# A change to a kernel

A Trainium2 kernel in raw Bass. Each change is traced through the code before it is run; then its result is given, and at the end why.

## The inputs

The reference program's inputs, by name, type and shape:

~~~text
x: float32 [16, 512, 384]
adj: float32 [16, 512, 512]
L0_gnn_Wq: float32 [384, 384]
L0_gnn_bq: float32 [384]
L0_gnn_Wk: float32 [384, 384]
L0_gnn_bk: float32 [384]
L0_gnn_Wv: float32 [384, 384]
L0_gnn_bv: float32 [384]
L0_gnn_beta: float32 []
L1_gnn_Wq: float32 [384, 384]
L1_gnn_Wk: float32 [384, 384]
L1_gnn_Wv: float32 [384, 384]
L1_gnn_bv: float32 [384]
L1_gnn_Wo: float32 [384, 384]
L1_gnn_bo: float32 [384]
~~~

## The kernel

This version passes the check below.

~~~python
from contextlib import ExitStack
import concourse.bass as bass
from concourse import mybir
F32 = mybir.dt.float32
F32R = mybir.dt.float32r
ACT = mybir.ActivationFunctionType
ALU = mybir.AluOpType
AX = mybir.AxisListType
B, N, D, H = 16, 512, 384, 12
HD = D // H
P = 128
NT = N // P
DT = D // P
HC = P // HD
STEPS = DT
TILES = HC * NT
UNITS = 2 * NT
KS = 3 * HD
RING = 4
TRING = 3
SCORE_UNITS = [range(0, 3), range(3, 6), range(6, 9), range(9, 12), range(12, 15), range(15, 16), (), ()]
EXP_UNITS = [(), (), range(0, 3), range(3, 6), range(6, 9), range(9, 12), range(12, 14), range(14, 16)]
HEAD_UNITS = [next(u for u, r in enumerate(SCORE_UNITS) if NT * j + NT - 1 in r) for j in range(HC)]
def per_graph(layer):
    kinds = {"scores": H * NT, "qk": 2 * DT, "hT": DT, "v": NT, "post": NT}
    return {**kinds, "zero": DT, "spread": DT} if layer else kinds
def chunk_ahead(c, n):
    return (c + n) // DT, (c + n) % DT
def extras(c, u, layer):
    d1, a1 = chunk_ahead(c, 1)
    d2, a2 = chunk_ahead(c, 2)
    out = [("scores", d1, a1 * TILES + n) for n in SCORE_UNITS[u]]
    out += [("shift", d1, a1 * HC + j) for j in range(HC) if HEAD_UNITS[j] == u]
    if u < 2:
        out += [("qk", d2, 2 * a2 + u)]
    if u == 5 and layer:
        out += [("zero", d2, a2)]
    if u == 6 and layer:
        out += [("spread", 0, c)]
    if c == 0:
        out += {3: [("stats", 1, 0)], 5: [("relu", 1, 0), ("post", -1, 0), ("post", -1, 1)], 6: [("post", -1, 2), ("post", -1, 3)],
                7: [("hT", 1, i) for i in range(DT)]}.get(u, [])
    if c == 0 and u >= 4:
        out += [("bias", 1, u - 4)]
    if c > 0 and u in (4, 6):
        out += [("v", 1, 2 * (c - 1) + (u - 4) // 2)]
    return out
def late(c, u, layer):
    before = extras(c, u - 1, layer) if u else extras(c - 1, UNITS - 1, layer) if c else []
    assert not (u == UNITS - 1 and c == STEPS - 1 and [x for x in extras(c, u, layer) if x[0] in per_graph(layer)])
    return [x for x in before if x[0] in per_graph(layer) and x[0] != "scores"]
def opening(layer):
    zero = [[("zero", 1, a)] if layer else [] for a in range(2)]
    out = [("stats", 1, 0), ("relu", 1, 0)] + [("hT", 1, i) for i in range(DT)]
    out += [("qk", 1, 0), ("qk", 1, 1)] + zero[0] + [("bias", 1, i) for i in range(NT)] + [("v", 1, i) for i in range(NT)]
    out += [("qk", 1, 2), ("qk", 1, 3)] + zero[1]
    for j in range(HC):
        out += [("scores", 1, j * NT + t) for t in range(NT)] + [("shift", 1, j)]
    return out
def closing():
    return [("post", -1, i) for i in range(NT)]
def runs(part, d):
    return not (part == "first" and d < 0 or part == "last" and d > 0)
class Ring:
    def __init__(self, layer):
        kinds = per_graph(layer)
        body = [i for c in range(STEPS) for u in range(UNITS) for i in extras(c, u, layer) if i[0] in kinds]
        self.slot, self.before = {}, {}
        last = [None] * RING
        for part, graph in (("opening", -1), ("first", 0), ("middle", 1), ("middle again", 2), ("last", 3), ("closing", 4)):
            items = {"opening": opening(layer), "closing": closing()}.get(part, body)
            for at, (kind, d, i) in enumerate(x for x in items if x[0] in kinds):
                if not runs(part, d):
                    continue
                s = at % RING
                p = last[s]
                self.slot[part, kind, d, i] = s
                self.before[part, kind, d, i] = None if p is None else (p[0], p[1] - graph, p[2])
                last[s] = (kind, graph + d, i)
        for (part, *item), s in self.slot.items():
            if part == "middle again":
                assert self.slot["middle", *item] == s
                assert self.before["middle", *item] == self.before[part, *item]
def layer_program(nc, layer, x_in, adj, wq, wk, wv, wo, bq, bk, bv, bo, beta, x_out, mem):
    scale = float(HD) ** -0.5 if layer == 0 else float(D) ** -0.5
    masked = -(2.0 ** 56)
    ring = Ring(layer)
    kinds = per_graph(layer)
    m = mem
    with ExitStack() as ctx:
        def sem(name):
            return ctx.enter_context(nc.semaphore(f"{name}_{layer}"))
        weights_in, x_loaded, adj_loaded = sem("weights_in"), sem("x_loaded"), sem("adj_loaded")
        res_loaded, x_stored = sem("res_loaded"), sem("x_stored")
        stacked = (sem("stacked_q"), sem("stacked_k"))
        const_set, ident_cleared, beta_done = sem("const_set"), sem("ident_cleared"), sem("beta_done")
        ready = {k: sem(f"{k}_ready") for k in kinds}
        probT_ready, pv_done = sem("probT_ready"), sem("pv_done")
        done = {k: sem(f"{k}_done") for k in kinds}
        shift_step, shift_done, exp_done = sem("shift_step"), sem("shift_done"), sem("exp_done")
        den_done, recip_done = sem("den_done"), sem("recip_done")
        probT_act, probT_dve, hi_done, ksum_done, o_done = (
            sem("probT_act"), sem("probT_dve"), sem("hi_done"), sem("ksum_done"), sem("o_done"))
        stats_done, mv_done, rstd_step, h_done = sem("stats_done"), sem("mv_done"), sem("rstd_step"), sem("h_done")
        mask_done, bias_done, biassum_done = sem("mask_done"), sem("bias_done"), sem("biassum_done")
        res_done = sem("res_done")
        block = ctx.enter_context(nc.Block())
        STACK_DMAS = 3 * HC
        WEIGHTS = 6 if layer else 7
        def nth(kind, b, i):
            return kinds[kind] * b + i + 1
        def bodies(eng, body):
            body("first", 0, 0)
            with eng.Fori(0, (B - 2) // 2) as pair:
                body("middle", pair * 2 + 1, 1)
                body("middle", pair * 2 + 2, 0)
            body("last", B - 1, (B - 1) % 2)
        def slab(par, a, d=0):
            return (par + d + a) % 2
        @block.sync
        def _(sp):
            for dst, src in ((m.wq, wq), (m.wk, wk), (m.wv, wv)) + (((m.wo, wo),) if layer else ()):
                sp.dma_start(dst[:], src.rearrange("(t p) n -> p t n", p=P)).then_inc(weights_in, 16)
            for dst, src in [(m.bvb, bv)] + ([(m.bob, bo)] if layer else []):
                sp.dma_start(dst[:], src.rearrange("(a n) -> a n", a=1).to_broadcast([P, D])).then_inc(weights_in, 16)
            if layer == 0:
                sp.dma_start(m.bq[:], bq).then_inc(weights_in, 16)
                sp.dma_start(m.bk[:], bk).then_inc(weights_in, 16)
                sp.dma_start(m.beta[:], beta.rearrange("(a n) -> a n", a=1).to_broadcast([P, 1])).then_inc(weights_in, 16)
            def stack(b, a, to, half):
                sp.wait_ge(done["qk"], nth("qk", b, 2 * a + half))
                dst = (m.qst, m.kst)[half][to]
                for j in range(HC):
                    for g, src in enumerate(((m.qhi, m.qhi, m.qlo), (m.khi, m.klo, m.khi))[half]):
                        sp.dma_start(dst[HD * g:HD * (g + 1), j, :].bitcast(F32),
                                     src[HD * j:HD * (j + 1), :].bitcast(F32)).then_inc(stacked[half], 16)
            def body(part, b, par):
                for c in range(STEPS):
                    for u in range(UNITS):
                        for kind, d, i in extras(c, u, layer):
                            if kind == "qk" and runs(part, d):
                                stack(b + d, i // 2, slab(par, i // 2, d), i % 2)
            for kind, d, i in opening(layer):
                if kind == "qk":
                    stack(0, i // 2, i // 2 % 2, i % 2)
            bodies(sp, body)
        @block.tensor
        def _(pe):
            def item(part, kind, d, i, b, par):
                g = b + d
                to = m.ring[:, ring.slot[part, kind, d, i], :]
                before = ring.before[part, kind, d, i]
                if before is not None:
                    k0, d0, i0 = before
                    pe.wait_ge(done[k0], nth(k0, b + d0, i0))
                if kind == "hT":
                    pe.wait_ge(h_done, NT * (g + 1))
                    for t in range(NT):
                        last = nc.tensor.transpose(to[:, P * t:P * (t + 1)], m.xin[:, t, P * i:P * (i + 1)], m.ident[:])
                if kind == "qk":
                    pe.wait_ge(done["hT"], nth("hT", g, DT - 1))
                    w, a = (m.wq, m.wk)[i % 2], i // 2
                    for t in range(DT):
                        last = nc.tensor.matmul(to, w[:, t, P * a:P * (a + 1)], m.hT[:, t, :], start=t == 0, stop=t == DT - 1)
                if kind == "v":
                    for t in range(DT):
                        last = nc.tensor.matmul(to[:, 0:D], m.hT[:, t, P * i:P * (i + 1)], m.wv[:, t, :], start=t == 0, stop=t == DT - 1)
                if kind == "scores":
                    a, j, t = i // TILES, i // NT % HC, i % NT
                    if i % TILES == 0:
                        for half in range(2):
                            pe.wait_ge(stacked[half], 16 * STACK_DMAS * (DT * g + a + 1))
                    at = slab(par, a, d)
                    last = nc.tensor.matmul(to, m.qst[at][0:KS, j, P * t:P * (t + 1)], m.kst[at][0:KS, j, :], start=True, stop=True)
                if kind == "zero":
                    pe.wait_ge(ksum_done, DT * g + i + 1)
                    for t in range(NT):
                        last = nc.tensor.matmul(to[:, HC * t:HC * (t + 1)], m.qhi[:, P * t:P * (t + 1)], m.ksum[:], start=True, stop=True)
                if kind == "spread":
                    pe.wait_ge(recip_done, DT * g + i + 1)
                    for t in range(NT):
                        for j in range(HC):
                            last = nc.tensor.matmul(to[HD * j:HD * (j + 1), P * t:P * (t + 1)],
                                                    m.recip[par][:, t, HC * i + j:HC * i + j + 1].to_broadcast([P, HD]),
                                                    m.ident[:], start=True, stop=True)
                if kind == "post":
                    if i == 0:
                        pe.wait_ge(o_done, DT * (g + 1))
                    for t in range(DT):
                        o = m.oT[:, t, P * i:P * (i + 1)]
                        if layer:
                            last = nc.tensor.matmul(to[:, 0:D], o, m.wo[:, t, :], start=t == 0, stop=t == DT - 1)
                        else:
                            last = nc.tensor.transpose(to[:, P * t:P * (t + 1)], o, m.ident[:])
                last.then_inc(ready[kind], 1)
            def pv(s, first, par, c, kt):
                pe.wait_ge(probT_act, UNITS * s + 2 * kt + 2)
                pe.wait_ge(probT_dve, UNITS * s + 2 * kt + 2)
                if kt == 0 and not first:
                    pe.wait_ge(o_done, s)
                for j in range(HC):
                    last = nc.tensor.matmul(m.psO[HD * j:HD * (j + 1), :], m.v[par][:, kt, P * c + HD * j:P * c + HD * (j + 1)],
                                            m.probT[:, kt % 2, j, :], start=kt == 0, stop=kt == NT - 1)
                last.then_inc(pv_done, 1)
            def body(part, b, par):
                for c in range(STEPS):
                    s = DT * b + c
                    opens = part == "first" and c == 0
                    if c == 0:
                        pe.wait_ge(done["v"], nth("v", b, NT - 1))
                    for u in range(UNITS):
                        kt, pair = u // 2, u % 2
                        for kind, d, i in extras(c, u, layer):
                            if kind == "scores" and runs(part, d):
                                item(part, kind, d, i, b, par)
                        for n in range(2):
                            j, use = 2 * pair + n, 2 * u + n
                            if kt == 0:
                                pe.wait_ge(exp_done, TILES * s + NT * (j + 1))
                            if not (opens and use < TRING):
                                pe.wait_ge((probT_dve, probT_act)[n], UNITS * s + u - 1 + n)
                            for t in range(NT):
                                last = nc.tensor.transpose(m.psT[:, (2 * UNITS * c + use) % TRING, P * t:P * (t + 1)],
                                                           m.prob[slab(par, c)][:, j, t, P * kt:P * (kt + 1)], m.ident[:])
                            last.then_inc(probT_ready, 1)
                        if u == 0 and not opens:
                            pv(s - 1, part == "first" and c == 1, par if c else 1 - par, (c - 1) % DT, NT - 1)
                        for kind, d, i in extras(c, u, layer):
                            if kind in kinds and kind != "scores" and runs(part, d):
                                item(part, kind, d, i, b, par)
                        if u in (2, 4, 6):
                            pv(s, opens, par, c, u // 2 - 1)
            pe.wait_ge(const_set, m.consts)
            pe.wait_ge(weights_in, 16 * WEIGHTS)
            for kind, d, i in opening(layer):
                if kind in kinds:
                    item("opening", kind, d, i, -1, 1)
            bodies(pe, body)
            pv(DT * B - 1, False, (B - 1) % 2, DT - 1, NT - 1)
            for kind, d, i in closing():
                item("closing", kind, d, i, B, B % 2)
        @block.vector
        def _(dve):
            def carry(u):
                nc.vector.memset(m.tick[:, u:u + 1], 0.0)
            def item(part, kind, d, i, b, par):
                g = b + d
                if kind in kinds:
                    frm = m.ring[:, ring.slot[part, kind, d, i], :]
                if kind == "scores":
                    a, j, t = i // TILES, i // NT % HC, i % NT
                    nc.vector.tensor_tensor_reduce(out=m.prob[slab(par, a, d)][:, j, t, :], in0=frm, in1=m.bias[(par + d) % 2][:, t, :],
                                                   scale=1.0, scalar=-3.0e38, op0=ALU.add, op1=ALU.max,
                                                   accum_out=m.max[:, t, j:j + 1]).then_inc(done["scores"], 1)
                if kind == "shift":
                    a, j = i // HC, i % HC
                    q = DT * g + a
                    dve.wait_ge(done["scores"], nth("scores", g, NT * i + NT - 1))
                    top, shift = m.max[:, :, j], m.shift[:, :, j]
                    if not (part == "opening"):
                        dve.wait_ge(exp_done, TILES * (q - 1) + NT * (j + 1))
                    if layer == 0:
                        nc.vector.tensor_scalar(shift, top, -scale, None, ALU.mult).then_inc(shift_done, 1)
                    else:
                        n = 2 * (HC * q + j)
                        nc.vector.tensor_scalar(m.topzero[:], top, 0.0, 1.0e30, ALU.is_equal, ALU.mult).then_inc(shift_step, 1)
                        dve.wait_ge(shift_step, n + 1)
                        nc.vector.scalar_tensor_tensor(out=m.mark[:], in0=m.rowsum[slab(par, a, d)][:, :, j], scalar=0.0, in1=m.topzero[:],
                                                       op0=ALU.is_equal, op1=ALU.mult).then_inc(shift_step, 1)
                        dve.wait_ge(shift_step, n + 2)
                        nc.vector.scalar_tensor_tensor(out=shift, in0=top, scalar=-scale, in1=m.mark[:],
                                                       op0=ALU.mult, op1=ALU.subtract).then_inc(shift_done, 1)
                if kind == "zero":
                    dve.wait_ge(ready["zero"], nth("zero", g, i))
                    if i == 0:
                        dve.wait_ge(biassum_done, g + 1)
                    nc.vector.tensor_tensor(m.rowsum[slab(par, i, d)][:], frm[:, 0:TILES].rearrange("p (t j) -> p t j", t=NT),
                                            m.biassum[(par + d) % 2][:].to_broadcast([P, NT, HC]), ALU.add).then_inc(done["zero"], 1)
                if kind == "qk":
                    a = i // 2
                    dve.wait_ge(hi_done, nth("qk", g, i))
                    hi, lo = ((m.qhi, m.qlo), (m.khi, m.klo))[i % 2]
                    b1 = (m.bq, m.bk)[i % 2][:, a:a + 1] if layer == 0 else 0.0
                    if layer and i % 2:
                        nc.vector.tensor_scalar(m.ksum[:], m.headmask[:], m.ksum1[:], None, ALU.mult).then_inc(ksum_done, 1)
                    nc.vector.scalar_tensor_tensor(out=lo[:], in0=frm, scalar=b1, in1=hi[:].bitcast(F32),
                                                   op0=ALU.add, op1=ALU.subtract).then_inc(done["qk"], 1)
                if kind == "v":
                    dve.wait_ge(ready["v"], nth("v", g, i))
                    nc.vector.tensor_tensor(m.v[(par + d) % 2][:, i, :], frm[:, 0:D], m.bvb[:], ALU.add).then_inc(done["v"], 1)
                if kind == "stats":
                    dve.wait_ge(x_loaded, 16 * (g + 1))
                    for t in range(NT):
                        nc.vector.bn_stats(m.stats[:, t, :], m.xin[:, t, :]).then_inc(stats_done, 1)
                    if part != "opening":
                        dve.wait_ge(h_done, NT * g)
                    dve.wait_ge(stats_done, NT * (g + 1))
                    carry(UNITS)
                    for t in range(NT):
                        nc.vector.bn_aggr(m.mv[:, t, :], m.stats[:, t, :]).then_inc(mv_done, 1)
                if kind == "bias":
                    bias = m.bias[(par + d) % 2][:, i, :]
                    n = NT * g + i
                    if i == 0:
                        dve.wait_ge(adj_loaded, 16 * (g + 1))
                    if layer == 0:
                        if not (part == "opening" and i == 0):
                            dve.wait_ge(bias_done, n)
                        nc.vector.tensor_scalar(m.mask[:], bias, 0.0, masked, ALU.is_le, ALU.mult).then_inc(mask_done, 1)
                        dve.wait_ge(mask_done, n + 1)
                        nc.vector.scalar_tensor_tensor(out=bias, in0=bias, scalar=m.betas[:], in1=m.mask[:],
                                                       op0=ALU.mult, op1=ALU.add).then_inc(bias_done, 1)
                    else:
                        nc.vector.tensor_scalar(bias, bias, 2.0 / scale, None, ALU.mult).then_inc(bias_done, 1)
                        if i == NT - 1:
                            dve.wait_ge(bias_done, n + 1)
                            nc.vector.tensor_reduce(m.biassum[(par + d) % 2][:], m.bias[(par + d) % 2][:], AX.X,
                                                    ALU.add).then_inc(biassum_done, 1)
                if kind == "post":
                    dve.wait_ge(ready["post"], nth("post", g, i))
                    if layer:
                        if i == 0:
                            dve.wait_ge(res_done, g + 1)
                        nc.vector.tensor_tensor(m.res[:, i, :], frm[:, 0:D], m.res[:, i, :], ALU.add).then_inc(done["post"], 1)
                    else:
                        dve.wait_ge(res_done, NT * g + i + 1)
                        nc.vector.tensor_tensor(m.onorm[:, i % 2, :].rearrange("p (h e) -> p h e", h=H),
                                                frm[:, 0:D].rearrange("p (h e) -> p h e", h=H),
                                                m.recip[(par + d) % 2][:, i, :].rearrange("p (h o) -> p h o", o=1).to_broadcast([P, H, HD]),
                                                ALU.mult).then_inc(done["post"], 1)
            def o_out(s, c):
                dve.wait_ge(pv_done, NT * (s + 1))
                dve.wait_ge(done["spread"], s + 1)
                nc.vector.tensor_tensor(m.oT[:, c, :], m.psO[:], m.rspread[:], ALU.mult).then_inc(o_done, 1)
            def body(part, b, par):
                for c in range(STEPS):
                    s = DT * b + c
                    opens = part == "first" and c == 0
                    for u in range(UNITS):
                        kt, pair = u // 2, u % 2
                        todo = [x for x in extras(c, u, layer) if runs(part, x[1])]
                        tiles = [x for x in todo if x[0] == "scores"]
                        if tiles:
                            _, d, i = tiles[-1]
                            if tiles[0][2] == 0:
                                dve.wait_ge(bias_done, NT * (b + d + 1))
                            dve.wait_ge(ready["scores"], nth("scores", b + d, i))
                            carry(u)
                        for kind, d, i in tiles + [x for x in late(c, u, layer) if runs(part, x[1])]:
                            item(part, kind, d, i, b, par)
                        if u == 0:
                            dve.wait_ge(exp_done, TILES * (s + 1))
                            if not opens:
                                dve.wait_ge(recip_done, s)
                            nc.vector.tensor_scalar(m.den[:], m.sums[slab(par, c)][:], 1.0e-30, None, ALU.add).then_inc(den_done, 1)
                            dve.wait_ge(den_done, s + 1)
                            nc.vector.reciprocal(m.recip[par][:, :, HC * c:HC * (c + 1)], m.den[:]).then_inc(recip_done, 1)
                        if u == 0 and layer and not opens:
                            o_out(s - 1, (c - 1) % DT)
                        dve.wait_ge(probT_ready, 2 * UNITS * s + 2 * u + 2)
                        if not (opens and kt < 2):
                            dve.wait_ge(pv_done, NT * s + kt - 1)
                        nc.vector.tensor_copy(m.probT[:, kt % 2, 2 * pair + 1, :],
                                              m.psT[:, (2 * UNITS * c + 2 * u + 1) % TRING, :]).then_inc(probT_dve, 1)
                        for kind, d, i in todo:
                            if kind not in kinds:
                                item(part, kind, d, i, b, par)
            dve.wait_ge(weights_in, 16 * WEIGHTS)
            dve.wait_ge(const_set, m.consts)
            if layer == 0:
                nc.vector.tensor_scalar(m.betas[:], m.beta[:], 1.0 / scale, None, ALU.mult).then_inc(beta_done, 1)
                dve.wait_ge(beta_done, 1)
            for kind, d, i in opening(layer):
                if kind == "zero" and i == 0:
                    continue
                if kind == "scores":
                    if i == 0:
                        dve.wait_ge(bias_done, NT)
                    dve.wait_ge(ready["scores"], nth("scores", 0, i))
                item("opening", kind, d, i, -1, 1)
                if kind == "bias" and i == NT - 1 and layer:
                    item("opening", "zero", 1, 0, -1, 1)
            bodies(dve, body)
            if layer:
                o_out(DT * B - 1, DT - 1)
            for kind, d, i in closing():
                item("closing", kind, d, i, B, B % 2)
        @block.scalar
        def _(act):
            def item(part, kind, d, i, b, par):
                g = b + d
                if kind in kinds:
                    frm = m.ring[:, ring.slot[part, kind, d, i], :]
                if kind == "exp":
                    a, j, t = i // TILES, i // NT % HC, i % NT
                    q = DT * g + a
                    at = slab(par, a, d)
                    if t == 0:
                        act.wait_ge(shift_done, HC * q + j + 1)
                    if i % TILES == 0 and not (part == "opening" or part == "first" and a <= 1 and d == 0):
                        act.wait_ge(den_done, q - 1)
                    tile = m.prob[at][:, j, t, :]
                    nc.scalar.activation(tile, tile, ACT.Exp, bias=m.shift[:, t, j:j + 1], scale=scale,
                                         accum_out=m.sums[at][:, t, j:j + 1]).then_inc(exp_done, 1)
                if kind == "relu":
                    act.wait_ge(rstd_step, 4 * (g + 1))
                    for t in range(NT):
                        nc.scalar.activation(m.xin[:, t, :], m.xin[:, t, :], ACT.Relu, bias=m.nmr[:, t:t + 1],
                                             scale=m.rstd[:, t:t + 1]).then_inc(h_done, 1)
                if kind == "hT":
                    act.wait_ge(ready["hT"], nth("hT", g, i))
                    nc.scalar.activation(m.hT[:, i, :], frm, ACT.Copy).then_inc(done["hT"], 1)
                if kind == "qk":
                    act.wait_ge(ready["qk"], nth("qk", g, i))
                    a = i // 2
                    if not (part == "opening" and a == 0):
                        act.wait_ge(stacked[i % 2], 16 * STACK_DMAS * (DT * g + a))
                    if layer == 0:
                        nc.scalar.activation((m.qhi, m.khi)[i % 2][:], frm, ACT.Identity,
                                             bias=(m.bq, m.bk)[i % 2][:, a:a + 1]).then_inc(hi_done, 1)
                    elif i % 2 == 0:
                        nc.scalar.activation(m.qhi[:], frm, ACT.Copy).then_inc(hi_done, 1)
                    else:
                        nc.scalar.activation(m.khi[:], frm, ACT.Copy, accum_out=m.ksum1[:]).then_inc(hi_done, 1)
                if kind == "spread":
                    act.wait_ge(ready["spread"], nth("spread", g, i))
                    if not (part == "first" and i == 0):
                        act.wait_ge(o_done, DT * g + i)
                    nc.scalar.activation(m.rspread[:], frm, ACT.Copy).then_inc(done["spread"], 1)
            def o_out(s, c):
                act.wait_ge(pv_done, NT * (s + 1))
                nc.scalar.activation(m.oT[:, c, :], m.psO[:], ACT.Copy).then_inc(o_done, 1)
            def body(part, b, par):
                for c in range(STEPS):
                    s = DT * b + c
                    opens = part == "first" and c == 0
                    for u in range(UNITS):
                        kt, pair = u // 2, u % 2
                        for kind, d, i in late(c, u, layer):
                            if runs(part, d):
                                item(part, kind, d, i, b, par)
                        act.wait_ge(probT_ready, 2 * UNITS * s + 2 * u + 1)
                        if not (opens and kt < 2):
                            act.wait_ge(pv_done, NT * s + kt - 1)
                        nc.scalar.activation(m.probT[:, kt % 2, 2 * pair, :],
                                             m.psT[:, (2 * UNITS * c + 2 * u) % TRING, :], ACT.Copy).then_inc(probT_act, 1)
                        if u == 0 and layer == 0 and not opens:
                            o_out(s - 1, (c - 1) % DT)
                        d, a = chunk_ahead(c, 1)
                        for n in EXP_UNITS[u] if runs(part, d) else ():
                            item(part, "exp", d, a * TILES + n, b, par)
                        for kind, d, i in extras(c, u, layer):
                            if kind not in kinds and runs(part, d):
                                item(part, kind, d, i, b, par)
            act.wait_ge(weights_in, 16 * WEIGHTS)
            for kind, d, i in opening(layer):
                item("opening", kind, d, i, -1, 1)
                if kind == "shift":
                    for t in range(NT):
                        item("opening", "exp", d, i * NT + t, -1, 1)
            bodies(act, body)
            if layer == 0:
                o_out(DT * B - 1, DT - 1)
        @block.gpsimd
        def _(pool):
            def carry(u):
                nc.gpsimd.tensor_tensor(m.tock[:, u:u + 1], m.negone[:, 0:1], m.negone[:, 0:1], ALU.mult)
            def load_graph(b, par):
                pool.dma_start(m.xin[:], x_in[b].rearrange("(t p) n -> p t n", p=P)).then_inc(x_loaded, 16)
                pool.dma_start(m.bias[par][:], adj[b].rearrange("(t p) n -> p t n", p=P)).then_inc(adj_loaded, 16)
            def load_residual(b):
                pool.dma_start(m.res[:], x_in[b].rearrange("(t p) n -> p t n", p=P)).then_inc(res_loaded, 16)
            def store(b):
                if layer:
                    pool.wait_ge(done["post"], nth("post", b, NT - 1))
                else:
                    pool.wait_ge(res_done, NT * (b + 1) + 2)
                carry(1)
                pool.dma_start(x_out[b].rearrange("(t p) n -> p t n", p=P), m.res[:]).then_inc(x_stored, 16)
            def item(part, kind, d, i, b, par):
                g = b + d
                if kind == "relu":
                    n = 4 * g
                    pool.wait_ge(mv_done, NT * (g + 1))
                    if part != "opening":
                        pool.wait_ge(h_done, NT * g)
                    nc.gpsimd.tensor_tensor(m.veps[:], m.mv[:, :, 1], m.eps[:], ALU.add).then_inc(rstd_step, 1)
                    pool.wait_ge(rstd_step, n + 1)
                    nc.gpsimd.tensor_tensor(m.rstd[:], m.veps[:], m.neghalf[:], ALU.pow).then_inc(rstd_step, 1)
                    pool.wait_ge(rstd_step, n + 2)
                    nc.gpsimd.tensor_tensor(m.meanr[:], m.mv[:, :, 0], m.rstd[:], ALU.mult).then_inc(rstd_step, 1)
                    pool.wait_ge(rstd_step, n + 3)
                    nc.gpsimd.tensor_tensor(m.nmr[:], m.meanr[:], m.negone[:], ALU.mult).then_inc(rstd_step, 1)
                if kind == "post" and layer == 0:
                    if i == 0:
                        pool.wait_ge(res_loaded, 16 * (g + 1))
                    pool.wait_ge(done["post"], nth("post", g, i))
                    nc.gpsimd.tensor_tensor(m.res[:, i, :], m.res[:, i, :], m.onorm[:, i % 2, :], ALU.add).then_inc(res_done, 1)
            def body(part, b, par):
                if runs(part, 1):
                    pool.wait_ge(done["hT"], nth("hT", b, DT - 1))
                    pool.wait_ge(bias_done, NT * (b + 1))
                    if part != "first":
                        pool.wait_ge(done["scores"], H * NT * b)
                    carry(0)
                    load_graph(b + 1, 1 - par)
                for c in range(STEPS):
                    for u in range(UNITS):
                        for kind, d, i in extras(c, u, layer):
                            if runs(part, d):
                                item(part, kind, d, i, b, par)
                    if c == 0:
                        if part != "first":
                            store(b - 1)
                            pool.wait_ge(x_stored, 16 * b)
                            carry(2)
                        load_residual(b)
                    if c == DT - 1 and layer:
                        pool.wait_ge(res_loaded, 16 * (b + 1))
                        nc.gpsimd.tensor_tensor(m.res[:], m.res[:], m.bob[:].rearrange("p (a n) -> p a n", a=1).to_broadcast([P, NT, D]),
                                                ALU.add).then_inc(res_done, 1)
            if layer == 0:
                nc.gpsimd.memset(m.onorm[:], 0.0).then_inc(res_done, 2)
            nc.gpsimd.memset(m.neghalf[:], -0.5).then_inc(const_set, 1)
            nc.gpsimd.memset(m.negone[:], -1.0).then_inc(const_set, 1)
            nc.gpsimd.memset(m.eps[:], 1e-5).then_inc(const_set, 1)
            nc.gpsimd.memset(m.ident[:], 0.0).then_inc(ident_cleared, 1)
            nc.gpsimd.memset(m.headmask[:], 1.0).then_inc(ident_cleared, 1)
            pool.wait_ge(ident_cleared, 2)
            nc.gpsimd.affine_select(out=m.ident[:], in_=m.ident[:], compare_op=ALU.not_equal, fill=1.0, base=0,
                                    pattern=[[-1, P]], channel_multiplier=1).then_inc(const_set, 1)
            nc.gpsimd.affine_select(out=m.headmask[:], in_=m.headmask[:], compare_op=ALU.is_ge, fill=0.0, base=0,
                                    pattern=[[-HD, HC]], channel_multiplier=1).then_inc(ident_cleared, 1)
            pool.wait_ge(ident_cleared, 3)
            nc.gpsimd.affine_select(out=m.headmask[:], in_=m.headmask[:], compare_op=ALU.is_ge, fill=0.0, base=HD - 1,
                                    pattern=[[HD, HC]], channel_multiplier=-1).then_inc(const_set, 1)
            pool.wait_ge(const_set, m.consts)
            load_graph(0, 0)
            if layer:
                pool.wait_ge(weights_in, 16 * WEIGHTS)
            for kind, d, i in opening(layer):
                item("opening", kind, d, i, -1, 1)
            bodies(pool, body)
            for kind, d, i in closing():
                item("closing", kind, d, i, B, B % 2)
            store(B - 1)
            pool.wait_ge(x_stored, 16 * B)
class Memory:
    def __init__(self, nc, ctx):
        def sb(name, shape, dt=F32):
            return ctx.enter_context(nc.sbuf_tensor(name, shape, dt))
        def ps(name, shape):
            return ctx.enter_context(nc.psum_tensor(name, shape, F32))
        self.consts = 5
        self.wq, self.wk, self.wv, self.wo = (sb(n, [P, DT, D]) for n in ("wq", "wk", "wv", "wo"))
        self.bq, self.bk = sb("bq", [P, DT]), sb("bk", [P, DT])
        self.bvb, self.bob = sb("bvb", [P, D]), sb("bob", [P, D])
        self.beta, self.betas = sb("beta", [P, 1]), sb("betas", [P, 1])
        self.ident, self.headmask = sb("ident", [P, P]), sb("headmask", [P, HC])
        self.neghalf, self.negone, self.eps = (sb(n, [P, NT]) for n in ("neghalf", "negone", "eps"))
        self.xin, self.res = sb("xin", [P, NT, D]), sb("res", [P, NT, D])
        self.stats, self.mv = sb("stats", [P, NT, 6]), sb("mv", [P, NT, 2])
        self.veps, self.rstd, self.meanr, self.nmr = (sb(n, [P, NT]) for n in ("veps", "rstd", "meanr", "nmr"))
        self.hT = sb("hT", [P, DT, N])
        self.qhi, self.qlo, self.khi, self.klo = (sb(n, [P, N], F32R) for n in ("qhi", "qlo", "khi", "klo"))
        self.qst = [sb(f"qst{a}", [P, HC, N], F32R) for a in range(2)]
        self.kst = [sb(f"kst{a}", [P, HC, N], F32R) for a in range(2)]
        self.v = [sb(f"v{i}", [P, NT, D]) for i in range(2)]
        self.bias = [sb(f"bias{i}", [P, NT, N]) for i in range(2)]
        self.biassum = [sb(f"biassum{i}", [P, NT, 1]) for i in range(2)]
        self.mask = sb("mask", [P, N])
        self.prob = [sb(f"prob{i}", [P, HC, NT, N]) for i in range(2)]
        self.probT = sb("probT", [P, 2, HC, N])
        self.max, self.shift = sb("max", [P, NT, HC]), sb("shift", [P, NT, HC])
        self.topzero, self.mark = sb("topzero", [P, NT]), sb("mark", [P, NT])
        self.rowsum = [sb(f"rowsum{i}", [P, NT, HC]) for i in range(2)]
        self.sums = [sb(f"sums{i}", [P, NT, HC]) for i in range(2)]
        self.den = sb("den", [P, NT, HC])
        self.recip = [sb(f"recip{i}", [P, NT, H]) for i in range(2)]
        self.rspread = sb("rspread", [P, N])
        self.ksum1, self.ksum = sb("ksum1", [P, 1]), sb("ksum", [P, HC], F32R)
        self.tick, self.tock = sb("tick", [P, UNITS + 1]), sb("tock", [P, 3])
        self.oT, self.onorm = sb("oT", [P, DT, N]), sb("onorm", [P, 2, D])
        self.psT = ps("psT", [P, TRING, N])
        self.psO = ps("psO", [P, N])
        self.ring = ps("ring", [P, RING, N])
def two_attention_layers(nc: bass.Bass, x, adj, wq0, bq0, wk0, bk0, wv0, bv0, beta0, wq1, wk1, wv1, bv1, wo1, bo1, out):
    x1 = nc.dram_tensor("x_between", [B, N, D], F32, kind="Internal").ap()
    with ExitStack() as ctx:
        mem = Memory(nc, ctx)
        layer_program(nc, 0, x, adj, wq0, wk0, wv0, None, bq0, bk0, bv0, None, beta0, x1, mem)
        layer_program(nc, 1, x1, adj, wq1, wk1, wv1, wo1, None, None, bv1, bo1, None, out, mem)
def kernel(x, adj, L0_gnn_Wq, L0_gnn_bq, L0_gnn_Wk, L0_gnn_bk, L0_gnn_Wv, L0_gnn_bv, L0_gnn_beta,
           L1_gnn_Wq, L1_gnn_Wk, L1_gnn_Wv, L1_gnn_bv, L1_gnn_Wo, L1_gnn_bo):
    import numpy as _np
    import concourse.bacc as _bacc
    from concourse import mybir as _mybir
    from concourse.bass_utils import run_bass_kernel_spmd as _run
    def columns(a):
        return _np.asarray(a).reshape(-1, 128).T
    ins = {
        "x": x, "adj": adj,
        "wq0": L0_gnn_Wq, "bq0": columns(L0_gnn_bq), "wk0": L0_gnn_Wk, "bk0": columns(L0_gnn_bk),
        "wv0": L0_gnn_Wv, "bv0": L0_gnn_bv, "beta0": _np.asarray(L0_gnn_beta).reshape(1),
        "wq1": _np.asarray(L1_gnn_Wq).T, "wk1": _np.asarray(L1_gnn_Wk).T, "wv1": _np.asarray(L1_gnn_Wv).T,
        "bv1": L1_gnn_bv, "wo1": _np.asarray(L1_gnn_Wo).T, "bo1": L1_gnn_bo,
    }
    nc = _bacc.Bacc("TRN2", target_bir_lowering=False, num_devices=1)
    arrays, args = {}, []
    for name, a in ins.items():
        a = _np.ascontiguousarray(a)
        arrays[f"in_{name}"] = a
        args.append(nc.dram_tensor(f"in_{name}", a.shape, _mybir.dt.from_np(a.dtype), kind="ExternalInput").ap())
    out = nc.dram_tensor("out_x", (16, 512, 384), _mybir.dt.float32, kind="ExternalOutput").ap()
    two_attention_layers(nc, *args, out)
    r = _run(nc, [arrays], core_ids=[0])
    return r.results[0]["out_x"]
~~~

## The check

Each version is built for the chip and then run in the instruction-level simulator with its race detector on. The run must end, and the outputs must be finite and agree with the reference within bounds. A version can fail by a data race, a semaphore race, a deadlock, NaN or inf, wrong values, a read of memory that it has not written, or a refusal by the build. The simulator fills memory that was never written with NaN and refuses most reads of bytes that still belong to an earlier tile.

## Change 1, to the kernel above

~~~diff
--- before.py
+++ after.py
@@ -20,6 +20,14 @@
 TRING = 3
 SCORE_UNITS = [range(0, 3), range(3, 6), range(6, 9), range(9, 12), range(12, 15), range(15, 16), (), ()]
 EXP_UNITS = [(), (), range(0, 3), range(3, 6), range(6, 9), range(9, 12), range(12, 14), range(14, 16)]
+QK_UNITS, ZERO_UNIT, SPREAD_UNIT, STATS_UNIT, RELU_UNIT = (6, 7), 1, 6, 0, 1
+POST_UNITS = [(0, 5), (0, 5), (0, 6), (0, 6)]
+HT_UNITS = [(0, 3), (0, 4), (0, 4)]
+V_UNITS = [(1, 4), (1, 5), (2, 4), (2, 5)]
+BIAS_UNITS = [(0, 2), (0, 3), (0, 4), (0, 5)]
+SKIP_UNIT = 6
+CARRY = (0, 1)
+assert min(QK_UNITS) >= next(u for u, r in enumerate(SCORE_UNITS) if TILES - 1 in r)
 HEAD_UNITS = [next(u for u, r in enumerate(SCORE_UNITS) if NT * j + NT - 1 in r) for j in range(HC)]
 def per_graph(layer):
     kinds = {"scores": H * NT, "qk": 2 * DT, "hT": DT, "v": NT, "post": NT}
@@ -31,24 +39,22 @@
     d2, a2 = chunk_ahead(c, 2)
     out = [("scores", d1, a1 * TILES + n) for n in SCORE_UNITS[u]]
     out += [("shift", d1, a1 * HC + j) for j in range(HC) if HEAD_UNITS[j] == u]
-    if u < 2:
-        out += [("qk", d2, 2 * a2 + u)]
-    if u == 5 and layer:
+    out += [("qk", 1, 2 * c + half) for half in range(2) if QK_UNITS[half] == u]
+    if u == ZERO_UNIT and layer:
         out += [("zero", d2, a2)]
-    if u == 6 and layer:
+    if u == SPREAD_UNIT and layer:
         out += [("spread", 0, c)]
     if c == 0:
-        out += {3: [("stats", 1, 0)], 5: [("relu", 1, 0), ("post", -1, 0), ("post", -1, 1)], 6: [("post", -1, 2), ("post", -1, 3)],
-                7: [("hT", 1, i) for i in range(DT)]}.get(u, [])
-    if c == 0 and u >= 4:
-        out += [("bias", 1, u - 4)]
-    if c > 0 and u in (4, 6):
-        out += [("v", 1, 2 * (c - 1) + (u - 4) // 2)]
+        out += [(kind, 1, 0) for kind, at in (("stats", STATS_UNIT), ("relu", RELU_UNIT)) if at == u]
+    out += [("post", -1, i) for i in range(NT) if POST_UNITS[i] == (c, u)]
+    out += [("hT", 1, i) for i in range(DT) if HT_UNITS[i] == (c, u)]
+    out += [("bias", 1, i) for i in range(NT) if BIAS_UNITS[i] == (c, u)]
+    out += [("v", 1, i) for i in range(NT) if V_UNITS[i] == (c, u)]
     return out
-def late(c, u, layer):
-    before = extras(c, u - 1, layer) if u else extras(c - 1, UNITS - 1, layer) if c else []
-    assert not (u == UNITS - 1 and c == STEPS - 1 and [x for x in extras(c, u, layer) if x[0] in per_graph(layer)])
-    return [x for x in before if x[0] in per_graph(layer) and x[0] != "scores"]
+def late(part, c, u, layer):
+    before = extras(c, u - 1, layer) if u else [(k, d - (not c), i) for k, d, i in extras((c - 1) % STEPS, UNITS - 1, layer)]
+    return [x for x in before if x[0] in per_graph(layer) and x[0] != "scores"
+            and (part != "first" if not c and not u else runs(part, x[1]))]
 def opening(layer):
     zero = [[("zero", 1, a)] if layer else [] for a in range(2)]
     out = [("stats", 1, 0), ("relu", 1, 0)] + [("hT", 1, i) for i in range(DT)]
@@ -56,6 +62,7 @@
     out += [("qk", 1, 2), ("qk", 1, 3)] + zero[1]
     for j in range(HC):
         out += [("scores", 1, j * NT + t) for t in range(NT)] + [("shift", 1, j)]
+    out += [("qk", 1, 4), ("qk", 1, 5)]
     return out
 def closing():
     return [("post", -1, i) for i in range(NT)]
@@ -64,19 +71,26 @@
 class Ring:
     def __init__(self, layer):
         kinds = per_graph(layer)
-        body = [i for c in range(STEPS) for u in range(UNITS) for i in extras(c, u, layer) if i[0] in kinds]
+        body = [[i for i in extras(c, u, layer) if i[0] in kinds] for c in range(STEPS) for u in range(UNITS)]
+        for skip in range(-sum(kinds.values()) % RING):
+            body[skip * UNITS + SKIP_UNIT].insert(0, None)
+        body = [i for unit in body for i in unit]
         self.slot, self.before = {}, {}
         last = [None] * RING
         for part, graph in (("opening", -1), ("first", 0), ("middle", 1), ("middle again", 2), ("last", 3), ("closing", 4)):
             items = {"opening": opening(layer), "closing": closing()}.get(part, body)
-            for at, (kind, d, i) in enumerate(x for x in items if x[0] in kinds):
-                if not runs(part, d):
+            for at, item in enumerate(x for x in items if x is None or x[0] in kinds):
+                if item is None or not runs(part, item[1]):
                     continue
+                kind, d, i = item
                 s = at % RING
                 p = last[s]
                 self.slot[part, kind, d, i] = s
                 self.before[part, kind, d, i] = None if p is None else (p[0], p[1] - graph, p[2])
                 last[s] = (kind, graph + d, i)
+        for part in ("middle", "last"):
+            for kind, d, i in late(part, 0, 0, layer):
+                self.slot.setdefault((part, kind, d, i), self.slot["middle", kind, d + 1, i])
         for (part, *item), s in self.slot.items():
             if part == "middle again":
                 assert self.slot["middle", *item] == s
@@ -295,7 +309,7 @@
                     if part != "opening":
                         dve.wait_ge(h_done, NT * g)
                     dve.wait_ge(stats_done, NT * (g + 1))
-                    carry(UNITS)
+                    carry(3 * UNITS)
                     for t in range(NT):
                         nc.vector.bn_aggr(m.mv[:, t, :], m.stats[:, t, :]).then_inc(mv_done, 1)
                 if kind == "bias":
@@ -340,13 +354,16 @@
                         kt, pair = u // 2, u % 2
                         todo = [x for x in extras(c, u, layer) if runs(part, x[1])]
                         tiles = [x for x in todo if x[0] == "scores"]
-                        if tiles:
-                            _, d, i = tiles[-1]
-                            if tiles[0][2] == 0:
+                        if tiles and tiles[0][2] == 0:
+                                d = tiles[0][1]
                                 dve.wait_ge(bias_done, NT * (b + d + 1))
-                            dve.wait_ge(ready["scores"], nth("scores", b + d, i))
-                            carry(u)
-                        for kind, d, i in tiles + [x for x in late(c, u, layer) if runs(part, x[1])]:
+                        for n, (kind, d, i) in enumerate(tiles):
+                            if n in CARRY:
+                                upto = tiles[min(x for x in (*CARRY, len(tiles)) if x > n) - 1]
+                                dve.wait_ge(ready["scores"], nth("scores", b + d, upto[2]))
+                                carry(3 * u + n)
+                            item(part, kind, d, i, b, par)
+                        for kind, d, i in late(part, c, u, layer):
                             item(part, kind, d, i, b, par)
                         if u == 0:
                             dve.wait_ge(exp_done, TILES * (s + 1))
@@ -436,9 +453,8 @@
                     opens = part == "first" and c == 0
                     for u in range(UNITS):
                         kt, pair = u // 2, u % 2
-                        for kind, d, i in late(c, u, layer):
-                            if runs(part, d):
-                                item(part, kind, d, i, b, par)
+                        for kind, d, i in late(part, c, u, layer):
+                            item(part, kind, d, i, b, par)
                         act.wait_ge(probT_ready, 2 * UNITS * s + 2 * u + 1)
                         if not (opens and kt < 2):
                             act.wait_ge(pv_done, NT * s + kt - 1)
@@ -579,7 +595,7 @@
         self.recip = [sb(f"recip{i}", [P, NT, H]) for i in range(2)]
         self.rspread = sb("rspread", [P, N])
         self.ksum1, self.ksum = sb("ksum1", [P, 1]), sb("ksum", [P, HC], F32R)
-        self.tick, self.tock = sb("tick", [P, UNITS + 1]), sb("tock", [P, 3])
+        self.tick, self.tock = sb("tick", [P, 3 * UNITS + 1]), sb("tock", [P, 3])
         self.oT, self.onorm = sb("oT", [P, DT, N]), sb("onorm", [P, 2, D])
         self.psT = ps("psT", [P, TRING, N])
         self.psO = ps("psO", [P, N])
~~~

### Trace

1. Hunks in order.
 - New unit tables: `QK_UNITS` to `SKIP_UNIT`, `CARRY`, and an import-time assert.
 - `extras`: qk becomes `("qk", 1, 2 * c + half)` at units 6 and 7 (slabs `qst`/`kst`, `qhi`/`khi`). zero moves to unit 1. stats, relu, hT, bias and v move.
 - `late` takes `part` and wraps from body to body.
 - `opening` gains qk 4 and 5.
 - `Ring` gets padding and slot entries for wrapped items (banks of `m.ring`).
 - DVE: carry column `3 * UNITS`, tiles waited for in two groups, new `late` call. ACT: new `late` call.
 - `tick` grows from 9 to 25 columns.

2. Build-time names and sizes. TILES is 16 and tile 15 lies in unit 5, so `min(QK_UNITS)` = 6 passes. Carry columns are at most 3·5+1 for tiles, and 24 for stats, of 25. The space sum is about 206.6 KB per partition against about 212,800 bytes, and growth is 64 bytes. It fits.

3. Ring counts. Layer 0 has 48+6+3+4+4 = 65, so three `None` entries, at flat units 6, 14 and 22, giving 68. Layer 1 has 71 and one `None`, giving 72. Both are multiples of 4, so the last entry, qk 5, sits in slot 3. The first body omits only posts, far from its end, so "middle" and "middle again" get the same `before`. The wrapped key ("middle","qk",0,5) takes the slot of ("middle","qk",1,5). It is absent from `before`, but only PE reads `before`, and PE never runs a late item. "last" gets the same slot through `setdefault`.

4. Can qk for chunk s+3 overwrite a slab still in use? Its slab is (s+3)%2, the one chunk s+1's scores read during chunk s. PE issues those scores in units 0 to 5 and qk in units 6 and 7. SP's stack waits `done["qk"]`, which follows `ready["qk"]`. The Trainium skill (TensorE page) states that matmuls complete in program order, so the scores have finished reading. Opening: chunk 0's scores come before qk 4 and 5, which rewrite slab 0. First body: qk(1,0) is q=3, slab 1, after chunk 1's scores. Safe.

5. Are the stacked counts unambiguous? Each stack adds 12·16 = 192 per half. ACT waits `16 * STACK_DMAS * (DT * g + a)` before writing the hi buffer, so DMAs of q+1 start only after all of q landed. For opening a=2 this is 384, from the stacks of qk 0 to 3. For the wrapped qk 5 in body b, g=b and a=2 give 192(3b+2), stacked earlier. One batch meets each value. The lo writes follow `hi_done`, and so that same wait.

6. Does zero see the right `qhi` and `ksum`? At chunk s unit 1 it wants chunk s+2, whose qk was issued at s-1 units 6 and 7. The next qk is at unit 6, after zero on PE. First body c=0 wants chunk 2, made by opening qk 4 and 5, and `ksum_done` ≥ 3 is met. Middle c=0 wants (b,2): DVE computes ksum in late at (0,0), before PE needs it at unit 1. `rowsum` slab s%2 was last read by shift in chunk s-1. These hold.

7. Ring deadlock is the real danger: DVE handles unit u's tiles before late items of u-1, and the second tile wait covers tile 3. With k non-score items in u-1, all retired by DVE, tile n looks back 4, so k ≥ 2 before a three-tile unit would cycle. Counts:
 - c=0: u1 has zero (layer 1), u3 has hT0, and u4 has hT1 and hT2 but u5 has only tile 15, which looks back to tile 13. u5 has post0 and post1, and u6 has no tiles.
 - u6 in layer 1 is None, qk0, spread, post2, post3. These reuse the slots of tile 15, post0, post1 and hT2. None refers to its own unit.
 - u7's qk1 reuses qk0, handled in late(u7), where DVE has no tiles.
 - c=1 u0: tiles 0, 1, 2 reuse spread, post2, post3 (layer 1) or qk0, post2, post3 (layer 0), all retired in u7. Tile 3 in u1 waits for qk1, retired in u0.
 - c=1 and c=2: v at u4 and u5 is one item each. Tile 15 looks back to tile 12.
 - Body boundary, layer 0: the end is v3, None, qk4, qk5. Tile 0 reuses v3, tile 2 qk4, and tile 3 in unit 1 reuses qk5, which late(0,0) retires with `nth("qk", b, 5)`.
 No cycle arises.

8. Opening and last. Layer 0's opening has 29 ring items, so qk5 has slot 0. First-body tile 0 waits for it, and DVE retires it in the opening itself. ACT does qk4 after the opening exps, whose shifts precede it on DVE. The first body drops the wrapped item by `part != "first"`. Last runs it once and issues no new qk. Nothing is left unretired.

9. Two tile waits. For n=0, `upto` is tile 0. For n=1 it is the final tile. With one tile, `min(1, 1) - 1` = 0. Every tile is covered before its read. `bias_done` is still awaited when index 0 opens a graph at c=2. Bias items now finish at (0,5).

10. Earlier stats and relu. DVE unit 0 waits `x_loaded` 16(b+2). Pool issues that load at the body start after hT and bias of graph b and scores of b-1, all finished in the preceding body. Does Pool wait on DVE unit 0 first? No: its relu at unit 1 waits `mv_done` only after issuing the load. ACT's relu ends unit 1, and PE's hT0 at unit 3 waits `h_done`. The mv and rstd rewrites keep `h_done`, NT·g.

11. Is `hT` rewritten too soon? Readers for graph b end with v3 at (2,5) and qk5 at (2,7) in body b-1. The new transposes are later on PE, and ACT waits `ready["hT"]`. qk at (0,6) waits done hT, retired by ACT at u5. `v[1-par]` is rewritten from (1,4), after the last PV of b-1 at (0,0).

12. Posts at (0,5) and (0,6). `o_done` 3b comes from o_out at u0. `oT[:, 0]` is rewritten after the PV at (1,0), later than the posts on PE. Pool handles them before `store(b - 1)`. The `onorm` alternation keeps its `res_done` wait.

13. Weighing. No fault was found on the traced paths. The riskiest new access is the stack DMA of q=s+3 into the slab of chunk s+1's scores. It is closed by `sp.wait_ge(done["qk"], ...)` with qk issued at units 6 and 7. The next riskiest, the wrapped qk 5, is closed by the `setdefault` slot and tile 3's `before` wait. The forecast is a pass, with residual risk in ring counts.

Verdict before the run: it passes the check (chance of passing: 88 in 100).

### Result

The version passed the check.

## Why change 1 passed

A near version deadlocked:

~~~text
DeadlockException: Deadlock detected!
simulate(): machine quiescent with 12 timeline(s) still parked — deadlock:
  Core 0: PE waits for DVE, DVE waits for PE.
  The program has branches, so an instruction said to be still to come may never run.
  Core 0: PE is stuck at I-11946 (FusedRegOps, just before kernel.py:184): qk_done_0 (Sem118) is 11 and must be >= 12. DVE I-3372 (TensorScalarPtr, kernel.py:296) would add 1, but comes 8 instructions after I-3363, where DVE is stuck; 12 more instructions would add to it.
[cut]
~~~

From that version to this one (the hunks that bear on the fault; 5 others are left out):

~~~diff
--- before.py
+++ after.py
@@ -24,6 +24,9 @@
 POST_UNITS = [(0, 5), (0, 5), (0, 6), (0, 6)]
 HT_UNITS = [(0, 3), (0, 4), (0, 4)]
-V_UNITS = [(1, 2), (1, 4), (2, 2), (2, 4)]
+V_UNITS = [(1, 4), (1, 5), (2, 4), (2, 5)]
 BIAS_UNITS = [(0, 2), (0, 3), (0, 4), (0, 5)]
+SKIP_UNIT = 6
+CARRY = (0, 1)
+assert min(QK_UNITS) >= next(u for u, r in enumerate(SCORE_UNITS) if TILES - 1 in r)
 HEAD_UNITS = [next(u for u, r in enumerate(SCORE_UNITS) if NT * j + NT - 1 in r) for j in range(HC)]
 def per_graph(layer):
@@ -69,12 +72,16 @@
     def __init__(self, layer):
         kinds = per_graph(layer)
-        body = [i for c in range(STEPS) for u in range(UNITS) for i in extras(c, u, layer) if i[0] in kinds]
+        body = [[i for i in extras(c, u, layer) if i[0] in kinds] for c in range(STEPS) for u in range(UNITS)]
+        for skip in range(-sum(kinds.values()) % RING):
+            body[skip * UNITS + SKIP_UNIT].insert(0, None)
+        body = [i for unit in body for i in unit]
         self.slot, self.before = {}, {}
         last = [None] * RING
         for part, graph in (("opening", -1), ("first", 0), ("middle", 1), ("middle again", 2), ("last", 3), ("closing", 4)):
             items = {"opening": opening(layer), "closing": closing()}.get(part, body)
-            for at, (kind, d, i) in enumerate(x for x in items if x[0] in kinds):
-                if not runs(part, d):
+            for at, item in enumerate(x for x in items if x is None or x[0] in kinds):
+                if item is None or not runs(part, item[1]):
                     continue
+                kind, d, i = item
                 s = at % RING
                 p = last[s]
~~~

The place most likely to break is the body boundary. `late` now retires the previous body's last ring item, qk 5, at unit (0,0), but only after DVE has taken tiles 0 to 2. So none of those tiles may reuse qk 5's slot.

`for skip in range(-sum(kinds.values()) % RING)` pads layer 0 from 65 to 68 entries and layer 1 from 71 to 72. Qk 5 then sits in slot 3, and tile 3, issued in unit 1, is the one that waits for it.

In the near version layer 0's body had 65 entries, so qk 5 was entry 64, in slot 0. Each body counts again from 0, so tile 0 took slot 0 too and its `before` was qk 5. In the second body PE waits for `nth("qk", 1, 5)` = 12, the value the message gives for `qk_done_0`, standing at 11. DVE is stuck before the `TensorScalarPtr` that would add 1, likely at `dve.wait_ge(ready["scores"], ...)`, since the message does not name that wait.

Splitting the tile wait would not have helped, because tile 0 itself is blocked. The deciding rule comes from the code: a slot's previous user, where DVE is what retires it, must be retired before DVE waits for its next user.

The trace in hindsight. The forecast was right. Step 7 decided it, with step 3: the layer 0 tail v3, None, qk4, qk5 puts tile 3, not tile 0, behind the wrapped item. One line of step 7 holds for layer 1 only: in layer 0 the entry four before qk 1 is a None, so qk 1 reuses the slot of hT 2, which ACT retires in unit 5, and the conclusion stands. Step 7 spelled out the boundary for layer 0 only. Layer 1 ends v3, qk4, spread, qk5 in 72 entries, so tile 3 again follows qk 5. Unpadded, with 71 entries, qk 5 would be in slot 2 and block tile 2 of unit 0 (not run). The result settles the closing doubt about ring counts in the simulator. It settles nothing about a chip.

To carry over. When a change lets a ring item be retired in the next loop body, compute its slot from the body's item count for each layer, and check that no tile awaited before its retirement reuses that slot.
